# A change to a kernel

A Trainium2 kernel in raw Bass. Each change is traced through the code before it is run; then its result is given, and at the end why.

## The inputs

From the reference program:

~~~python
kernel_name = 'mk_cond_resid_d4_seqx_r8_8e6844'
~~~

The reference program's inputs, by name, type and shape:

~~~text
x: float32 [8, 128, 512]
itok_B_6_15: int32 [8]
itok_B_0_23: int32 [8]
condB_codebook: float32 [8]
itok_Bx16_0_63: int32 [8, 16]
itok_B_207_1644: int32 [8]
L0_cond_base_weight: float32 [512, 512]
L0_cond_base_bias: float32 [512]
L0_cond_lora_A_w: float32 [32, 16, 512]
L0_cond_lora_B_w: float32 [32, 512, 16]
L1_cond_W: float32 [512, 512]
L1_cond_b: float32 [512]
L1_cond_lora_As: float32 [32, 512, 16]
L1_cond_lora_Bs: float32 [32, 16, 512]
L2_cond_weight: float32 [512, 512]
L2_cond_scale_log: float32 [512, 4, 1]
L2_cond_lora_A: float32 [64, 512]
L2_cond_lora_B: float32 [512, 64]
L3_cond_Wq: float32 [4096, 512]
L3_cond_Wk: float32 [1024, 512]
L3_cond_Wv: float32 [1024, 512]
L3_cond_Wo: float32 [512, 4096]
L3_cond_q_norm_w: float32 [128]
L3_cond_k_norm_w: float32 [128]
L3_cond_k_cache: float32 [64, 32, 8, 128]
L3_cond_v_cache: float32 [64, 32, 8, 128]
~~~

## The kernel

This version passes the check below. Parts that the changes do not touch are left out, as marked.

~~~python
import math
from contextlib import ExitStack
import numpy as np
import concourse.bass as bass
from concourse import mybir
F32 = mybir.dt.float32
F32R = mybir.dt.float32r
I32 = mybir.dt.int32
ACT = mybir.ActivationFunctionType
ALU = mybir.AluOpType
AX = mybir.AxisListType
P = 128
B, T, DM = 8, 128, 512
C = DM // P
TOK = B * T
HALF = TOK // 2
R = 16
GROUPS = 4
R2 = 64
NCODE = 8
HQ, HK, D = 32, 8, 128
REP = HQ // HK
PAGES, PS, NPP = 64, 32, 16
PROW = HK * PS
L = NPP * PS
KEYS = L + T
KT = KEYS // P
KH = KEYS // 2
# ... lines 29 to 31 left out
WCHUNK = WCOLS // B
GATHER_SP = 52
EPS = 1e-6
NEG = -1e30
HD = D // 2
# ... lines 37 to 42 left out
def program(nc, x_t, ids0, ids1, codebook, table, lens, w0_t, b0, a0, bm0, w1_t, b1, a1, bm1,
            w2, scale_log, lora_a, lora_b_t, w_units, qw, kw, pages, inv_freq, out):
    with ExitStack() as ctx:
        def sb(name, shape, dt=F32):
            return ctx.enter_context(nc.sbuf_tensor(name, shape, dt))
        def sem(name):
            return ctx.enter_context(nc.semaphore(name))
        x_parts = nc.dram_tensor("x_parts", [B, P, 2, C, T], F32, kind="Internal").ap()
        rope_tabs = nc.dram_tensor("rope_tabs", [B, P, 4, D], F32, kind="Internal").ap()
        mask_rows = nc.dram_tensor("mask_rows", [B, L], F32, kind="Internal").ap()
        kv_batch = nc.dram_tensor("kv_batch", [B, NPP, D, 2, PROW], F32, kind="Internal").ap()
# ... lines 54 to 66 stand in the diff
        def sb(name, shape, dt=F32):
            return ctx.enter_context(nc.sbuf_tensor(name, shape, dt))
        def sem(name):
            return ctx.enter_context(nc.semaphore(name))
        page_ids = sb("page_ids", [1, B * NPP], I32)
        xt = sb("xt", [P, C, TOK])
        xh, xl = sb("xh", [P, C, TOK], F32R), sb("xl", [P, C, TOK], F32R)
        w_raw = sb("w_raw", [P, C, DM])
# ... lines 75 to 80 stand in the diff
        ah, al = sb("ah", [P, 2, C, P], F32R), sb("al", [P, 2, C, P], F32R)
        bh, bl = sb("bh", [P, 2, DM], F32R), sb("bl", [P, 2, DM], F32R)
        own = sb("own", [P, B, T])
        hid = sb("hid", [P, 2, HALF])
        hidh, hidl = sb("hidh", [P, 2, HALF], F32R), sb("hidl", [P, 2, HALF], F32R)
        bias = sb("bias", [P, 2, C])
        la, lbt = sb("la", [R2, DM]), sb("lbt", [R2, DM])
        slog, scale, rscale = (sb(n, [P, C * GROUPS]) for n in ("slog", "scale", "rscale"))
        euler = sb("euler", [P, C * GROUPS])
# ... lines 90 to 105 stand in the diff
        pm = [ctx.enter_context(nc.psum_tensor(f"pm{i}", [P, DM], F32)) for i in range(2)]
        ld_table = sem("ld_table")
        ld_ids, ld_w0, ld_w1, ld_w2n = sem("ld_ids"), sem("ld_w0"), sem("ld_w1"), sem("ld_w2n")
        ld_x = [sem("ld_x0"), sem("ld_x1")]
        ld_adapt = [sem("ld_adapt0"), sem("ld_adapt1")]
        ld_w2, ld_small, ld_head = sem("ld_w2"), sem("ld_small"), sem("ld_head")
        consts = sem("consts")
        pool_step = sem("pool_step")
        hi_done, lo_done = sem("hi_done"), sem("lo_done")
        hid_hi, hid_lo = sem("hid_hi"), sem("hid_lo")
        misc_done = sem("misc_done")
        misc_free = [sem("misc_free0"), sem("misc_free1")]
        chunk_done = sem("chunk_done")
        resid = sem("resid")
        xh_new, xl_new = sem("xh_new"), sem("xl_new")
        dve_step = sem("dve_step")
        weff_done, weff_hi = sem("weff_done"), sem("weff_hi")
        trig_in, trig_out = sem("trig_in"), sem("trig_out")
        codes_done, normed = sem("codes_done"), sem("normed")
        tabs_done, tabs_sent = sem("tabs_done"), [sent["tabs0"], sent["tabs1"]]
        mask_done = sem("mask_done")
        rows_done = sem("rows_done")
        GR = 6
# ... lines 129 to 134 stand in the diff
        def half(g):
            return slice((g % 2) * HALF, (g % 2 + 1) * HALF)
        block = ctx.enter_context(nc.Block())
        def gather(eng, first, last, name):
            rows = kv_batch.rearrange("b g d s n -> (b g) (d s n)")
            with eng.Fori(first, last) as n:
                page = eng.value_load(page_ids[0:1, bass.ds(n, 1)], min_val=0, max_val=PAGES - 1)
                eng.dma_start(rows[n], pages[page]).then_inc(sent[name], 16)
        def adapter_loads(eng, layer, first, last):
            a, bm = ((a0, bm0), (a1, bm1))[layer]
            for b in range(first, last):
                s = eng.value_load(ids[0:1, layer * B + b:layer * B + b + 1], min_val=0, max_val=31)
                rows = slice(b * R, (b + 1) * R)
                eng.dma_start(a_raw[rows, layer, :], a[s]).then_inc(ld_adapt[layer], 16)
                eng.dma_start(bm_raw[rows, layer, :], bm[s]).then_inc(ld_adapt[layer], 16)
        @block.sync
        def _(sp):
            sp.dma_start(ids[:, 0:B], ids0).then_inc(ld_ids, 16)
            sp.dma_start(ids[:, B:2 * B], ids1).then_inc(ld_ids, 16)
# ... lines 154 to 156 left out
            for t in range(2):
                if t == 0:
                    sp.dma_start(w_raw[:, :, :], w0_t.rearrange("(c p) o -> p c o", p=P)).then_inc(ld_w0, 16)
                sp.dma_start(xt[:, :, t * HALF:(t + 1) * HALF],
                             x_t[:, t * HALF:(t + 1) * HALF].rearrange("(c p) t -> p c t", p=P)).then_inc(ld_x[t], 16)
# ... lines 162 to 164 left out
            sp.dma_start(w2n, w2.rearrange("(k p) i -> p k i", p=P)).then_inc(ld_w2n, 16)
            adapter_loads(sp, 1, 0, B)
            sp.wait_ge(lo_done, LO["W0"])
            sp.dma_start(w_raw[:, :, :], w1_t.rearrange("(c p) o -> p c o", p=P)).then_inc(ld_w1, 16)
            sp.wait_ge(ld_table, 16)
            gather(sp, 0, GATHER_SP, "pages_sp")
            for j in range(B):
                sp.dma_start(w_first[:, j * WCHUNK:(j + 1) * WCHUNK], w_units[j]).then_inc(ld_head, 16)
            sp.wait_ge(mask_done, 1)
            sp.dma_start(mask_rows, maskb[:, :]).then_inc(sent["mask"], 16)
# ... lines 175 to 191 stand in the diff
            pool.memset(own[:, :, :], 1.0).then_inc(pool_step, 1)
            pool.memset(euler[:, :], math.e).then_inc(pool_step, 1)
            pool.wait_ge(pool_step, 3)
            pool.affine_select(out=ident[:, :], in_=ident[:, :], compare_op=ALU.not_equal, fill=1.0,
                               base=0, pattern=[[-1, P]], channel_multiplier=1).then_inc(consts, 1)
            pool.affine_select(out=own[:, :, :], in_=own[:, :, :], compare_op=ALU.is_ge, fill=0.0,
                               base=0, pattern=[[-R, B], [0, T]], channel_multiplier=1).then_inc(pool_step, 1)
            pool.wait_ge(pool_step, 4)
            pool.affine_select(out=own[:, :, :], in_=own[:, :, :], compare_op=ALU.is_ge, fill=0.0,
                               base=R - 1, pattern=[[R, B], [0, T]], channel_multiplier=-1).then_inc(consts, 1)
            pool.dma_start(slog[:, :], scale_log).then_inc(ld_small, 16)
            pool.dma_start(cb_raw[:, :], codebook.partition_broadcast(P)).then_inc(ld_small, 16)
            pool.dma_start(lens_i[:, :], lens.partition_broadcast(P)).then_inc(ld_small, 16)
            pool.dma_start(len_row_i[:, :], lens.rearrange("o b -> b o")).then_inc(ld_small, 16)
            pool.dma_start(invf[:, :], inv_freq.partition_broadcast(P)).then_inc(ld_small, 16)
            pool.dma_start(bias[:, 0, :], b0).then_inc(ld_small, 16)
            pool.dma_start(bias[:, 1, :], b1).then_inc(ld_small, 16)
            pool.dma_start(nw[:, 0, :, :].rearrange("p h d -> p (h d)"), qw.partition_broadcast(P)).then_inc(ld_small, 16)
            pool.dma_start(nw[:, 1, :, :].rearrange("p h d -> p (h d)"), kw.partition_broadcast(P)).then_inc(ld_small, 16)
            pool.iota(tok_i[:, :], pattern=[[0, 1]], base=0, channel_multiplier=1).then_inc(consts, 1)
            pool.iota(key_i[:, :], pattern=[[1, L]], base=0, channel_multiplier=0).then_inc(consts, 1)
# ... lines 213 to 216 left out
            for k in range(C):
# ... lines 218 to 222 left out
                pool.tensor_tensor(w2n[:, k, :], w2n[:, k, :], delta[:, k, :], ALU.add).then_inc(pool_step, 1)
# ... lines 224 to 230 left out
        def _(act):
            def copy(dst, src, **kw):
                return act.activation(dst, src, ACT.Copy, **kw)
            def adapters_high(layer):
                m = JOB[f"TA{layer}"]
                act.wait_ge(misc_done, m + 1)
                copy(ah[:, layer, :, :].rearrange("p c r -> p (c r)"), pm[m % 2][:, :]).then_inc(hi_done, 1)
                act.wait_ge(ld_adapt[layer], 16 * 2 * B)
                copy(bh[:, layer, :], bm_raw[:, layer, :]).then_inc(hi_done, 1)
# ... lines 240 to 242 left out
            copy(wh[:, 0, :, :], w_raw[:, :, :]).then_inc(hi_done, 1)
            act.wait_ge(ld_x[0], 16)
            copy(xh[:, :, half(0)], xt[:, :, half(0)]).then_inc(hi_done, 1)
            for k in range(C):
                m = JOB[f"D{k}"]
                act.wait_ge(misc_done, m + 1)
                copy(delta[:, k, :], pm[m % 2][:, :], scale=0.5).then_inc(misc_free[m % 2], 1)
            adapters_high(0)
            act.wait_ge(ld_x[1], 16)
            copy(xh[:, :, half(1)], xt[:, :, half(1)]).then_inc(hi_done, 1)
            def hidden_hi(g):
                m = JOB[f"H{g}"]
                act.wait_ge(misc_free[m % 2], m // 2 + 1)
                if g >= 2:
                    act.wait_ge(chunk_done, 4 * (g - 1))
                copy(hidh[:, g % 2, :], hid[:, g % 2, :]).then_inc(hid_hi, 1)
            def split_hi(g):
                act.wait_ge(chunk_done, 4 * (g + 1))
# ... lines 261 to 266 stand in the diff
                copy(wh[:, 0, :, k * P:(k + 1) * P],
                     pm[m % 2][:, :].rearrange("p (c o) -> p c o", c=C)).then_inc(weff_hi, 1)
            act.wait_ge(ld_w1, 16)
            copy(wh[:, 1, :, :], w_raw[:, :, :]).then_inc(hi_done, 1)
            hidden_hi(0)
            hidden_hi(1)
            split_hi(0)
            adapters_high(1)
# ... lines 275 to 292 stand in the diff
                copy(acc[:, b, :], pm[m % 2][:, :]).then_inc(rows_done, 1)
        @block.tensor
        def _(pe):
            pe.wait_ge(consts, 1)
# ... lines 297 to 314 left out
            def hidden(g):
                layer = g // 2
                bank = misc(f"H{g}")
                for c in range(C):
# ... lines 319 to 328 stand in the diff
                    for c in range(C):
                        mm = three(po[n % 6][:, :], wh[:, slot, c, cols], wl[:, slot, c, cols],
                                   xh[:, c, half(g)], xl[:, c, half(g)], c == 0, layer == 2 and c == C - 1)
                    return mm
                def adapter(o):
                    if o == 0:
                        pe.wait_ge(hid_hi, g + 1)
                        pe.wait_ge(hid_lo, g + 1)
# ... lines 337 to 355 stand in the diff
                pe.wait_ge(misc_free[m % 2], m // 2 + 1)
            def weff(k):
                pe.wait_ge(weff_done, k + 1)
                bank = misc(f"WT{k}")
                for c in range(C):
                    mm = pe.transpose(bank[:, c * P:(c + 1) * P], delta[:, k, c * P:(c + 1) * P], ident[:, :])
                mm.then_inc(misc_done, 1)
            def adapters_ready(layer):
                m = JOB[f"TA{layer}"]
                pe.wait_ge(hi_done, HI[f"BM{layer}"])
                pe.wait_ge(lo_done, LO[f"BM{layer}"])
# ... lines 367 to 381 left out
            def parts_ready(g):
                pe.wait_ge(xh_new, C * (g - 1))
                pe.wait_ge(xl_new, C * (g - 1))
            parts_ready(2)
            adapters_ready(1)
            hidden(2)
            weff(0)
            group(2)
            parts_ready(3)
# ... lines 391 to 405 stand in the diff
                for c in range(C):
                    mm = pe.transpose(bank[:, c * P:(c + 1) * P], xt[:, c, b * T:(b + 1) * T], ident[:, :])
                mm.then_inc(misc_done, 1)
        @block.vector
        def _(dve):
            steps = [0]
            def link(ins):
                steps[0] += 1
                ins.then_inc(dve_step, 1)
                dve.wait_ge(dve_step, steps[0])
            def low(dst, src, hi):
                return dve.tensor_tensor(dst, src, hi, ALU.subtract)
            def adapters_low(layer):
                m = JOB[f"TA{layer}"]
                dve.wait_ge(hi_done, HI[f"TA{layer}"])
                low(al[:, layer, :, :].rearrange("p c r -> p (c r)"), pm[m % 2][:, :],
                    ah[:, layer, :, :].rearrange("p c r -> p (c r)")).then_inc(misc_free[m % 2], 1)
                dve.wait_ge(hi_done, HI[f"BM{layer}"])
                low(bl[:, layer, :], bm_raw[:, layer, :], bh[:, layer, :]).then_inc(lo_done, 1)
            def hidden_mask(g):
                m = JOB[f"H{g}"]
                dve.wait_ge(misc_done, m + 1)
                if g == 0:
                    dve.wait_ge(consts, 2)
                dve.scalar_tensor_tensor(
                    out=hid[:, g % 2, :], in0=pm[m % 2][:, :], scalar=float(1 + g // 2),
                    in1=own[:, 4 * (g % 2):4 * (g % 2) + 4, :].rearrange("p b t -> p (b t)"),
                    op0=ALU.mult, op1=ALU.mult).then_inc(misc_free[m % 2], 1)
# ... lines 434 to 451 stand in the diff
            def mark(ins):
                steps[0] += 1
# ... lines 454 to 468 stand in the diff
                else:
                    dve.wait_ge(weff_done, k)
                dve.wait_ge(normed, k + 1)
                leg(qa, k, 0, ALU.is_le, 0)
                n1 = leg(qb_, k, 0, ALU.is_gt, 1)
                leg(qc, k, 2, ALU.is_le, 2)
                n2 = leg(qd, k, 2, ALU.is_gt, 3)
                n1 = join(qa, qb_, n1)
                n2 = join(qc, qd, n2)
                n1 = mask_by(qa, k, 1, ALU.is_le, n1)
                n2 = mask_by(qc, k, 1, ALU.is_gt, n2)
                leg(qe, k, 4, ALU.is_le, 4)
                n3 = leg(qf, k, 4, ALU.is_gt, 5)
                return join(qa, qc, n2), n3
            def codes_right(k, left, n3):
                scale_k = scale[:, k * GROUPS:(k + 1) * GROUPS].unsqueeze(2).broadcast_to([P, GROUPS, DM // GROUPS])
                leg(qb_, k, 6, ALU.is_le, 6)
                n2 = leg(qd, k, 6, ALU.is_gt, 7)
                n3 = join(qe, qf, n3)
                n2 = join(qb_, qd, n2)
                n3 = mask_by(qe, k, 5, ALU.is_le, n3)
                n2 = mask_by(qb_, k, 5, ALU.is_gt, n2)
                left = mask_by(qa, k, 3, ALU.is_le, left)
# ... lines 492 to 503 stand in the diff
                low(wl[:, 0, :, k * P:(k + 1) * P], pm[m % 2][:, :].rearrange("p (c o) -> p c o", c=C),
                    wh[:, 0, :, k * P:(k + 1) * P]).then_inc(misc_free[m % 2], 1)
            def codes():
                dve.wait_ge(ld_small, 16 * SMALL)
                link(dve.tensor_reduce(cb_max[:, :], cb_raw[:, :], AX.X, ALU.max, apply_absolute_value=True))
                link(dve.tensor_scalar(cb_max[:, :], cb_max[:, :], 1e-8, None, ALU.max))
                link(dve.reciprocal(cb_inv[:, :], cb_max[:, :]))
                link(dve.tensor_scalar(cb[:, :], cb_raw[:, :], cb_inv[:, 0:1], None, ALU.mult))
# ... lines 512 to 515 left out
            def angles():
# ... lines 517 to 520 left out
                dve.tensor_scalar(maskb[:, :], key_f[:, :], len_row[:, 0:1], NEG,
                                  ALU.is_ge, ALU.mult).then_inc(mask_done, 1)
# ... lines 523 to 531 left out
                dve.tensor_scalar(turn[:, :, :], ang[:, :, :], -1.0, None, ALU.mult).then_inc(trig_in, 1)
# ... lines 533 to 536 left out
            def rope_tables():
                dve.tensor_scalar(nws[:, :, 0, :], nw[:, :, 1, :], -1.0, None, ALU.mult)
                link(dve.tensor_copy(nws[:, :, 1, :], nw[:, :, 0, :]))
                dve.wait_ge(trig_out, 2)
                for b in range(B):
                    if b >= 2:
                        dve.wait_ge(tabs_sent[b % 2], 16 * (b // 2))
                    for trig, w, k in ((cosv, nw, 0), (sinv, nws, 1)):
                        last = dve.tensor_tensor(
                            tabs[:, b % 2, k::2, :].rearrange("p s (h d) -> p s h d", h=2),
                            trig[:, b, :].unsqueeze(1).unsqueeze(1).broadcast_to([P, 2, 2, HD]),
                            w[:, :, :, :], ALU.mult)
                    last.then_inc(tabs_done, 1)
            dve.wait_ge(hi_done, HI["W0"])
            low(wl[:, 0, :, :], w_raw[:, :, :], wh[:, 0, :, :]).then_inc(lo_done, 1)
            dve.wait_ge(hi_done, HI["X0"])
            low(xl[:, :, half(0)], xt[:, :, half(0)], xh[:, :, half(0)]).then_inc(lo_done, 1)
            adapters_low(0)
            dve.wait_ge(hi_done, HI["X1"])
            low(xl[:, :, half(1)], xt[:, :, half(1)], xh[:, :, half(1)]).then_inc(lo_done, 1)
            codes()
            dve.wait_ge(hi_done, HI["W1"])
            low(wl[:, 1, :, :], w_raw[:, :, :], wh[:, 1, :, :]).then_inc(lo_done, 1)
            hidden_mask(0)
            hidden_low(0)
            hidden_mask(1)
            hidden_low(1)
# ... lines 564 to 604 stand in the diff
        squares = sb("squares", [P, REP + 1, D])
        power = sb("power", [P, REP])
        root = sb("root", [P, REP])
        k_mean, k_rstd = sb("k_mean", [P, 1]), sb("k_rstd", [P, 1])
        q_scale, q_neg = sb("q_scale", [P, REP]), sb("q_neg", [P, REP])
        q1, q2, qr = (sb(n, [P, REP, D]) for n in ("q1", "q2", "qr"))
        k1, k2, kr = (sb(n, [P, D]) for n in ("k1", "k2", "kr"))
        qh, ql = sb("qh", [P, REP * T], F32R), sb("ql", [P, REP * T], F32R)
# ... lines 613 to 615 left out
        ph, pl = sb("ph", [P, KT, REP * T], F32R), sb("pl", [P, KT, REP * T], F32R)
        oh, ol = sb("oh", [P, REP * T], F32R), sb("ol", [P, REP * T], F32R)
        sc = ctx.enter_context(nc.psum_tensor("sc", [P, 4, DM], F32))
        pq = ctx.enter_context(nc.psum_tensor("pq", [P, DM], F32))
        pkv = ctx.enter_context(nc.psum_tensor("pkv", [P, DM], F32))
# ... lines 621 to 632 stand in the diff
        def head_off(u):
            return ((u // B) % 2) * WCOLS
        W0_PARTS = [(lo, min(lo + WQKV // C, WCOLS)) for lo in range(0, WCOLS, WQKV // C)]
        N_W = UNITS - B
        block = ctx.enter_context(nc.Block())
        @block.sync
# ... lines 639 to 664 stand in the diff
            def store(b):
                wait(sp, "added", REP * (UNITS - B + b + 1))
                sp.dma_start(out[b], acc[:, b, :]).then_inc(S["out_sent"], 16)
            def body(i, k_next=True, weights=True, stored=False):
                v_load(i + 1)
                if weights:
                    w_load(i + 2)
                mask_load(i + 1)
                if k_next:
                    x_load(i + 2)
                    tabs_load(i + 2)
# ... lines 676 to 693 stand in the diff
            with sp.Fori(N_W - 2, N_W + 1) as i:
                body(i, weights=False)
            with sp.Fori(N_W + 1, UNITS - 2) as i:
                body(i, weights=False, stored=True)
# ... lines 698 to 702 left out
        def _(pool):
            def normal(u):
                wait(pool, "k_sq", u + 1)
                wait(pool, "k_roped", u)
                pool.sem_inc(S["sums_seen"], 1)
                pool.tensor_scalar(k_mean[:, :], sums[:, REP:REP + 1], 1.0 / D, EPS, ALU.mult, ALU.add)\
                    .then_inc(S["stats_step"], 1)
                pool.wait_ge(S["stats_step"], 2 * u + 1)
                pool.tensor_tensor(k_rstd[:, :], k_mean[:, :], power[:, 0:1], ALU.pow).then_inc(S["k_norm"], 1)
            def q_scales(u):
                wait(pool, "q_sq", u + 1)
                wait(pool, "exp_done", REP * u)
                pool.sem_inc(S["sums_seen"], 1)
                pool.tensor_scalar(root[:, :], sums[:, 0:REP], 1.0, D * EPS, ALU.mult, ALU.add)\
                    .then_inc(S["stats_step"], 1)
                pool.wait_ge(S["stats_step"], 2 * u + 2)
                pool.tensor_tensor(q_scale[:, :], root[:, :], power[:, :], ALU.pow).then_inc(S["scales"], 1)
                pool.wait_ge(S["scales"], 2 * u + 1)
                pool.sem_inc(S["sums_seen"], 1)
                pool.tensor_scalar(q_neg[:, :], q_scale[:, :], -1.0, None, ALU.mult).then_inc(S["scales"], 1)
            def q_sum(u):
                wait(pool, "q_parts", u + 1)
                wait(pool, "q_turned", u)
                pool.tensor_tensor(qr[:, :, :], q1[:, :, :], q2[:, :, :], ALU.add).then_inc(S["q_roped"], 1)
            def k_low(u):
                wait(pool, "k_hi", u + 1)
                pool.tensor_tensor(kl[:, 0:L], k_raw[:, :], kh[:, 0:L], ALU.subtract).then_inc(S["k_lo"], 1)
# ... lines 730 to 747 left out
            pool.memset(power[:, :], -0.5).then_inc(S["ready"], 1)
            pool.wait_ge(S["ready"], 1)
# ... lines 750 to 762 left out
        def _(act):
            def copy(dst, src, **kw):
                return act.activation(dst, src, ACT.Copy, **kw)
# ... lines 766 to 776 left out
            def k_high(u):
                wait(act, "s_done", REP * u)
                act.wait_ge(S["ld_k"], 16 * (u + 1))
                copy(kh[:, 0:L], k_raw[:, :]).then_inc(S["k_hi"], 1)
            def v_high(u):
                wait(act, "o_done", u)
                act.wait_ge(S["ld_v"], 16 * (u + 1))
                copy(vh[:, 0:L // P, :], v_raw[:, :, :]).then_inc(S["v_hi"], 1)
                wait(act, "kv_done", u + 1)
                copy(vh[:, L // P, :], pkv[:, D:2 * D]).then_inc(S["vnew_hi"], 1)
            def w_high(n):
                wait(act, "kv_done", n)
                act.wait_ge(S["ld_w"], 16 * (n + 1))
                copy(w_split[:, 0, bass.ds(((n + B) % (2 * B)) * WCHUNK, WCHUNK)], w_raw_u[:, :])\
                    .then_inc(S["w_hi"], 1)
            def o_high(u):
                wait(act, "o_done", u + 1)
                wait(act, "wo_done", REP * u)
                copy(oh[:, :], py[:, :]).then_inc(S["o_hi"], 1)
            def softmax(u, h):
                n = REP * u + h + 1
                wait(act, "masked", n)
                copy(shift[:, h:h + 1], mx[:, h:h + 1], scale=q_neg[:, h:h + 1]).then_inc(S["shifted"], 1)
# ... lines 800 to 802 left out
            def p_high(u, n):
                wait(act, "p_turned", KT * u + n + 1)
                copy(ph[:, n, :], sc[:, n % 4, :]).then_inc(S["p_hi"], 1)
            def q_high(u):
                wait(act, "q_turned", u + 1)
                copy(qh[:, :], pq[:, :]).then_inc(S["q_hi"], 1)
            def new_k_high(u):
                wait(act, "k_turned", u + 1)
                copy(kh[:, L:KEYS], px[:, 0:T]).then_inc(S["kt_hi"], 1)
# ... lines 812 to 836 left out
            for lo, hi in W0_PARTS:
                copy(w_split[:, 0, lo:hi], w_first[:, lo:hi]).then_inc(S["w0_hi"], 1)
# ... lines 839 to 852 left out
        def _(pe):
# ... lines 854 to 857 left out
            def project(u, bank, lo, hi):
                off = head_off(u)
                for c in range(C):
                    if isinstance(u, int) and u == 0:
                        pe.wait_ge(S["w0_lo"], c + 1)
# ... lines 863 to 866 left out
            def project_q(u):
                pe.wait_ge(S["ld_x"], 16 * (u + 1))
                wait(pe, "w_lo", (u // B) * B + 1)
                project(u, pq[:, :], 0, REP * D).then_inc(S["q_done"], 1)
            def project_kv(u):
                wait(pe, "vnew_lo", u)
                project(u, pkv[:, 0:2 * D], REP * D, (REP + 2) * D).then_inc(S["kv_done"], 1)
# ... lines 874 to 878 left out
            def turn_k(u):
                pe.wait_ge(S["k_roped"], u + 1)
                wait(pe, "added", REP * (u - 1))
                pe.transpose(px[:, 0:T], kr[:, :], ident[:, :]).then_inc(S["k_turned"], 1)
            def score(u, h):
# ... lines 884 to 891 left out
                for s in range(2):
                    keys = slice(s * KH, (s + 1) * KH)
# ... lines 894 to 913 left out
            def output(u, h):
                if h == 0:
                    pe.wait_ge(S["o_lo"], u + 1)
                    if isinstance(u, int) and u == 0:
                        pe.wait_ge(S["w0_lo"], len(W0_PARTS))
# ... lines 919 to 964 left out
        def _(dve):
            def low(dst, src, hi):
                return dve.tensor_tensor(dst, src, hi, ALU.subtract)
            def mask_max(u, h):
                n = REP * u + h + 1
                dve.wait_ge(S["s_done"], n)
                dve.sem_inc(S["scores_seen"], 1)
                dve.tensor_tensor_reduce(
# ... lines 973 to 975 left out
                    op0=ALU.add, op1=ALU.max, accum_out=mx[:, h:h + 1]).then_inc(S["masked"], 1)
            def rope_q(u):
                dve.wait_ge(S["q_sq"], u + 1)
                dve.wait_ge(S["ld_tabs"], 16 * (u + 1))
# ... lines 980 to 987 left out
            def rope_k(u):
# ... lines 989 to 996 left out
                dve.tensor_tensor(kr[:, :], k1[:, :], k2[:, :], ALU.add).then_inc(S["k_roped"], 1)
# ... lines 998 to 1000 left out
            def o_low(u):
                dve.wait_ge(S["o_hi"], u + 1)
                low(ol[:, :], py[:, :], oh[:, :]).then_inc(S["o_lo"], 1)
            def v_new_low(u):
                dve.wait_ge(S["vnew_hi"], u + 1)
                low(vl[:, L // P, :], pkv[:, D:2 * D], vh[:, L // P, :]).then_inc(S["vnew_lo"], 1)
            def p_low(u, n):
                dve.wait_ge(S["p_hi"], KT * u + n + 1)
                low(pl[:, n, :], sc[:, n % 4, :], ph[:, n, :]).then_inc(S["p_lo"], 1)
            def q_low(u):
                dve.wait_ge(S["q_hi"], u + 1)
                low(ql[:, :], pq[:, :], qh[:, :]).then_inc(S["q_lo"], 1)
            def new_k_low(u):
                dve.wait_ge(S["kt_hi"], u + 1)
                low(kl[:, L:KEYS], px[:, 0:T], kh[:, L:KEYS]).then_inc(S["kt_lo"], 1)
            def add(u, h):
# ... lines 1017 to 1020 left out
                part = acc[:, bass.ds(u % B, 1), :].rearrange("p o n -> p (o n)")
                dve.scalar_tensor_tensor(out=part, in0=out_bank[h % 2][:, :], scalar=inv_total[:, h:h + 1],
                                         in1=part, op0=ALU.mult, op1=ALU.add).then_inc(S["added"], 1)
# ... lines 1024 to 1068 left out
def kernel(x, itok_B_6_15, itok_B_0_23, condB_codebook, itok_Bx16_0_63, itok_B_207_1644,
# ... lines 1070 to 1085 left out
    w_units = turned(np.concatenate([qkv, o], axis=2).reshape(HK, P, B, WCHUNK), 0, 2, 1, 3)
# ... lines 1087 to 1122 left out
~~~

## The check

Each version is built for the chip and then run in the instruction-level simulator with its race detector on. The run must end, and the outputs must be finite and agree with the reference within bounds. A version can fail by a data race, a semaphore race, a deadlock, NaN or inf, wrong values, a read of memory that it has not written, or a refusal by the build. The simulator fills memory that was never written with NaN and refuses most reads of bytes that still belong to an earlier tile.

## Change 1, to the kernel above

~~~diff
--- before.py
+++ after.py
@@ -54,13 +54,20 @@
         ident = sb("ident", [P, P])
         w_first = sb("w_first", [P, WCOLS])
         acc = sb("acc", [P, B, DM])
+        x_unit = sb("x_unit", [P, 2, C, T], F32R)
+        tabs_u = sb("tabs_u", [P, 4, D])
+        mask_u = sb("mask_u", [P, KEYS])
+        k_raw = sb("k_raw", [P, L])
+        v_raw = sb("v_raw", [P, L // P, D])
+        unit_bufs = (x_unit, tabs_u, mask_u, k_raw, v_raw)
+        loaded = {n: sem(n) for n in ("ld_x", "ld_tabs", "ld_mask", "ld_k", "ld_v")}
         sent = {n: sem(f"sent_{n}") for n in ("x_half0", "x_half1", "tabs0", "tabs1", "mask",
                                               "pages_sp", "pages_pool")}
-        linear_layers(nc, x_parts, rope_tabs, mask_rows, kv_batch, ident, w_first, acc, sent, x_t, ids0,
+        linear_layers(nc, x_parts, rope_tabs, mask_rows, kv_batch, ident, w_first, acc, unit_bufs, loaded, sent, x_t, ids0,
                       ids1, codebook, lens, w0_t, b0, a0, bm0, w1_t, b1, a1, bm1, w2,
                       scale_log, lora_a, lora_b_t, w_units, qw, kw, pages, table, inv_freq)
-        attention(nc, x_parts, rope_tabs, mask_rows, kv_batch, ident, w_first, acc, sent, w_units, out)
-def linear_layers(nc, x_parts, rope_tabs, mask_rows, kv_batch, ident, w_first, acc, sent, x_t, ids0, ids1,
+        attention(nc, x_parts, rope_tabs, mask_rows, kv_batch, ident, w_first, acc, unit_bufs, loaded, sent, w_units, out)
+def linear_layers(nc, x_parts, rope_tabs, mask_rows, kv_batch, ident, w_first, acc, unit_bufs, loaded, sent, x_t, ids0, ids1,
                   codebook, lens, w0_t, b0, a0, bm0, w1_t, b1, a1, bm1, w2, scale_log,
                   lora_a, lora_b_t, w_units, qw, kw, pages, table, inv_freq):
     with ExitStack() as ctx:
@@ -75,6 +82,7 @@
         wh = sb("wh", [P, 2, C, DM], F32R)
         wl = sb("wl", [P, 2, C, DM], F32R)
         ids = sb("ids", [1, 2 * B], I32)
+        x_unit, tabs_u, mask_u, k_raw, v_raw = unit_bufs
         a_raw = acc[:, 0:2, :]
         bm_raw = acc[:, 2:4, :]
         w2n = acc[:, 4:4 + C, :]
@@ -90,16 +98,17 @@
         cb_raw, cb = sb("cb_raw", [P, NCODE]), sb("cb", [P, NCODE])
         cb_max, cb_inv, thr = sb("cb_max", [P, 1]), sb("cb_inv", [P, 1]), sb("thr", [P, NCODE])
         delta = sb("delta", [P, C, DM])
-        qa, qb_, qc, qd, qe, qf = (sb(n, [P, DM]) for n in ("qa", "qb_", "qc", "qd", "qe", "qf"))
+        chosen = sb("chosen", [P, 6, DM])
+        qa, qb_, qc, qd, qe, qf = (chosen[:, n, :] for n in range(6))
         lens_i, lens_f = sb("lens_i", [P, B], I32), sb("lens_f", [P, B])
         tok_i, tok_f = sb("tok_i", [P, 1], I32), sb("tok_f", [P, 1])
         key_i, key_f = sb("key_i", [B, L], I32), sb("key_f", [B, L])
         pos = sb("pos", [P, B])
         invf = sb("invf", [P, HD])
-        ang, turn, cosv, sinv = (sb(n, [P, B, HD]) for n in ("ang", "turn", "cosv", "sinv"))
+        ang, turn, cosv, sinv = (w_raw[:, c, :].rearrange("p (b d) -> p b d", b=B) for c in range(4))
         nw = sb("nw", [P, 2, 2, HD])
         nws = sb("nws", [P, 2, 2, HD])
-        tabs = sb("tabs", [P, 2, 4, D])
+        tabs = chosen[:, 0:2, :].rearrange("p s (k d) -> p s k d", k=4)
         len_row_i, len_row = sb("len_row_i", [B, 1], I32), sb("len_row", [B, 1])
         maskb = sb("maskb", [B, L])
         po = [ctx.enter_context(nc.psum_tensor(f"po{i}", [P, DM], F32)) for i in range(6)]
@@ -129,6 +138,10 @@
         JOB = {n: m for m, n in enumerate(["D0", "D1", "D2", "D3", "TA0", "H0", "H1", "TA1", "H2", "WT0",
                                            "H3", "WT1", "WT2", "WT3"]
                                           + [f"ROWS{b}" for b in range(B)])}
+        ORDER2 = [(4, 0), (4, 1), (5, 0), (5, 1), (4, 2), (5, 2), (4, 3), (5, 3)]
+        LAYER2_PARTS = [4 * 5, 4 * 6]
+        def place(g, o):
+            return 4 * g + o if g < 4 else 16 + ORDER2.index((g, o))
         HI = {n: m + 1 for m, n in enumerate(["W0", "X0", "TA0", "BM0", "X1", "W1", "TA1", "BM1"])}
         LO = {n: m + 1 for m, n in enumerate(["W0", "X0", "BM0", "X1", "W1", "BM1"])}
         SMALL = 9
@@ -175,17 +188,27 @@
             for b in range(B):
                 sp.wait_ge(tabs_done, b + 1)
                 sp.dma_start(rope_tabs[b], tabs[:, b % 2, :, :]).then_inc(tabs_sent[b % 2], 16)
-            for b in range(B):
-                sp.wait_ge(xh_new, C * (5 + b // 4))
-                sp.wait_ge(xl_new, C * (5 + b // 4))
-                for s, part in enumerate((xh, xl)):
-                    sp.dma_start(x_parts[b, :, s], part[:, :, b * T:(b + 1) * T].bitcast(F32))\
-                        .then_inc(sent[f"x_half{b // 4}"], 16)
+            for h in range(2):
+                for b in range(h * B // 2, (h + 1) * B // 2):
+                    sp.wait_ge(xh_new, LAYER2_PARTS[h])
+                    sp.wait_ge(xl_new, LAYER2_PARTS[h])
+                    for s, part in enumerate((xh, xl)):
+                        sp.dma_start(x_parts[b, :, s], part[:, :, b * T:(b + 1) * T].bitcast(F32))\
+                            .then_inc(sent[f"x_half{h}"], 16)
+                if h == 0:
+                    sp.wait_ge(sent["mask"], 16)
+                    load_mask(sp, 0, mask_rows, mask_u).then_inc(loaded["ld_mask"], 16)
+                    for t in tabs_sent:
+                        sp.wait_ge(t, 16 * B // 2)
+                    load_tabs(sp, 0, rope_tabs, tabs_u).then_inc(loaded["ld_tabs"], 16)
+                    sp.wait_ge(sent["pages_sp"], 16 * GATHER_SP)
+                    sp.wait_ge(sent["pages_pool"], 16 * (B * NPP - GATHER_SP))
+                    load_keys(sp, 0, kv_batch, k_raw).then_inc(loaded["ld_k"], 16)
+                    load_values(sp, 0, kv_batch, v_raw).then_inc(loaded["ld_v"], 16)
+            sp.wait_ge(sent["x_half0"], 16 * B)
+            load_x(sp, 0, x_parts, x_unit).then_inc(loaded["ld_x"], 16)
             sp.wait_ge(ld_head, 16 * B)
-            sp.wait_ge(sent["mask"], 16)
-            for h in range(2):
-                sp.wait_ge(sent[f"x_half{h}"], 16 * B)
-                sp.wait_ge(tabs_sent[h], 16 * B // 2)
+            sp.wait_ge(sent["x_half1"], 16 * B)
         @block.gpsimd
         def _(pool):
             pool.memset(ident[:, :], 0.0).then_inc(pool_step, 1)
@@ -261,6 +284,11 @@
                 for c in range(C):
                     act.wait_ge(resid, 4 * g + c + 1)
                     copy(xh[:, c, half(g)], xt[:, c, half(g)]).then_inc(xh_new, 1)
+            def split_hi_2():
+                for g, o in sorted(ORDER2):
+                    act.wait_ge(chunk_done, place(g, C - 1) + 1)
+                    act.wait_ge(resid, place(g, o) + 1)
+                    copy(xh[:, o, half(g)], xt[:, o, half(g)]).then_inc(xh_new, 1)
             def weff_high(k):
                 m = JOB[f"WT{k}"]
                 act.wait_ge(misc_done, m + 1)
@@ -275,18 +303,17 @@
             hidden_hi(2)
             split_hi(1)
             weff_high(0)
+            split_hi(2)
             hidden_hi(3)
-            split_hi(2)
+            split_hi(3)
             weff_high(1)
-            split_hi(3)
             weff_high(2)
             weff_high(3)
             act.wait_ge(trig_in, 1)
             act.activation(sinv[:, :, :], ang[:, :, :], ACT.Sin).then_inc(trig_out, 1)
             act.wait_ge(trig_in, 2)
             act.activation(cosv[:, :, :], turn[:, :, :], ACT.Sin).then_inc(trig_out, 1)
-            split_hi(4)
-            split_hi(5)
+            split_hi_2()
             for b in range(B):
                 m = JOB[f"ROWS{b}"]
                 act.wait_ge(misc_done, m + 1)
@@ -319,10 +346,10 @@
                     mm = three(bank[:, :], ah[:, layer, c, :], al[:, layer, c, :],
                                xh[:, c, half(g)], xl[:, c, half(g)], c == 0, c == C - 1)
                 mm.then_inc(misc_done, 1)
-            def group(g):
+            def group(g, chunk=None):
                 layer, slot = g // 2, (g // 2) % 2
                 def base(o):
-                    n = 4 * g + o
+                    n = place(g, o)
                     if n >= 6:
                         pe.wait_ge(resid, n - 5)
                     cols = slice(o * P, (o + 1) * P)
@@ -337,19 +364,14 @@
                     cols = slice(o * P, (o + 1) * P)
                     return three(po[(4 * g + o) % 6][:, :], bh[:, layer, cols], bl[:, layer, cols],
                                  hidh[:, g % 2, :], hidl[:, g % 2, :], False, True)
+                if chunk is not None:
+                    base(chunk).then_inc(chunk_done, 1)
+                    return
                 for o in range(C):
-                    if layer == 2:
-                        if g == 4:
-                            if o == C - 1:
-                                weff(C - 1)
-                            weff_ready(o)
-                        base(o).then_inc(chunk_done, 1)
-                    else:
-                        base(o)
-                        if o >= 1:
-                            adapter(o - 1).then_inc(chunk_done, 1)
-                if layer < 2:
-                    adapter(C - 1).then_inc(chunk_done, 1)
+                    base(o)
+                    if o >= 1:
+                        adapter(o - 1).then_inc(chunk_done, 1)
+                adapter(C - 1).then_inc(chunk_done, 1)
             def weff_ready(k):
                 m = JOB[f"WT{k}"]
                 pe.wait_ge(weff_hi, k + 1)
@@ -391,15 +413,19 @@
             hidden(3)
             weff(1)
             group(3)
-            weff(2)
             parts_ready(4)
-            group(4)
-            parts_ready(5)
-            group(5)
+            for g, o in ORDER2:
+                if g == 4:
+                    if o >= 2:
+                        weff(o)
+                    weff_ready(o)
+                elif o == 0:
+                    parts_ready(5)
+                group(g, o)
             pe.wait_ge(misc_free[0], 7)
             pe.wait_ge(misc_free[1], 7)
             for b in range(B):
-                pe.wait_ge(resid, 4 * (5 + b // 4))
+                pe.wait_ge(resid, place(4 + b // 4, C - 1) + 1)
                 if b >= 2:
                     pe.wait_ge(rows_done, b - 1)
                 bank = pm[JOB[f"ROWS{b}"] % 2]
@@ -434,18 +460,24 @@
             def hidden_low(g):
                 dve.wait_ge(hid_hi, g + 1)
                 low(hidl[:, g % 2, :], hid[:, g % 2, :], hidh[:, g % 2, :]).then_inc(hid_lo, 1)
+            def residual_2():
+                for n, (g, o) in enumerate(ORDER2):
+                    dve.wait_ge(chunk_done, 17 + n)
+                    dve.tensor_tensor(xt[:, o, half(g)], po[(16 + n) % 6][:, :], xt[:, o, half(g)], ALU.add)\
+                        .then_inc(resid, 1)
+                    if n == 1:
+                        rope_tables()
+                for m, (g, o) in enumerate(sorted(ORDER2)):
+                    dve.wait_ge(xh_new, 17 + m)
+                    low(xl[:, o, half(g)], xt[:, o, half(g)], xh[:, o, half(g)]).then_inc(xl_new, 1)
             def residual(g):
                 layer = g // 2
                 for o in range(C):
                     n = 4 * g + o
                     dve.wait_ge(chunk_done, n + 1)
-                    if layer < 2:
-                        dve.scalar_tensor_tensor(out=xt[:, o, half(g)], in0=po[n % 6][:, :],
-                                                 scalar=bias[:, layer, o:o + 1], in1=xt[:, o, half(g)],
-                                                 op0=ALU.add, op1=ALU.add).then_inc(resid, 1)
-                    else:
-                        dve.tensor_tensor(xt[:, o, half(g)], po[n % 6][:, :], xt[:, o, half(g)], ALU.add)\
-                            .then_inc(resid, 1)
+                    dve.scalar_tensor_tensor(out=xt[:, o, half(g)], in0=po[n % 6][:, :],
+                                             scalar=bias[:, layer, o:o + 1], in1=xt[:, o, half(g)],
+                                             op0=ALU.add, op1=ALU.add).then_inc(resid, 1)
                 for o in range(C):
                     dve.wait_ge(xh_new, 4 * g + o + 1)
                     low(xl[:, o, half(g)], xt[:, o, half(g)], xh[:, o, half(g)]).then_inc(xl_new, 1)
@@ -454,15 +486,15 @@
                 ins.then_inc(dve_step, 1)
                 return steps[0]
             def leg(dst, k, t, keep, code):
-                return mark(dve.tensor_scalar(dst[:, :], w2n[:, k, :], thr[:, t:t + 1], cb[:, code:code + 1],
+                return mark(dve.tensor_scalar(dst, w2n[:, k, :], thr[:, t:t + 1], cb[:, code:code + 1],
                                               keep, ALU.mult))
             def mask_by(dst, k, t, keep, after):
                 dve.wait_ge(dve_step, after)
-                return mark(dve.scalar_tensor_tensor(out=dst[:, :], in0=w2n[:, k, :], scalar=thr[:, t:t + 1],
-                                                     in1=dst[:, :], op0=keep, op1=ALU.mult))
+                return mark(dve.scalar_tensor_tensor(out=dst, in0=w2n[:, k, :], scalar=thr[:, t:t + 1],
+                                                     in1=dst, op0=keep, op1=ALU.mult))
             def join(dst, other, after):
                 dve.wait_ge(dve_step, after)
-                return mark(dve.tensor_tensor(dst[:, :], dst[:, :], other[:, :], ALU.add))
+                return mark(dve.tensor_tensor(dst, dst, other, ALU.add))
             def codes_left(k):
                 if k == 0:
                     dve.wait_ge(codes_done, 1)
@@ -492,12 +524,12 @@
                 n2 = join(qe, qb_, n2)
                 n2 = mask_by(qe, k, 3, ALU.is_gt, n2)
                 dve.wait_ge(dve_step, n2)
-                link(dve.tensor_tensor(qa[:, :], qa[:, :], qe[:, :], ALU.add))
-                link(dve.tensor_tensor(qa[:, :], qa[:, :], w2n[:, k, :], ALU.subtract))
-                link(dve.tensor_tensor(qa[:, :], qa[:, :], w2n[:, k, :], ALU.add))
-                link(dve.tensor_tensor(qa[:, :].rearrange("p (g i) -> p g i", g=GROUPS),
-                                       qa[:, :].rearrange("p (g i) -> p g i", g=GROUPS), scale_k, ALU.mult))
-                dve.tensor_tensor(delta[:, k, :], delta[:, k, :], qa[:, :], ALU.add).then_inc(weff_done, 1)
+                link(dve.tensor_tensor(qa, qa, qe, ALU.add))
+                link(dve.tensor_tensor(qa, qa, w2n[:, k, :], ALU.subtract))
+                link(dve.tensor_tensor(qa, qa, w2n[:, k, :], ALU.add))
+                link(dve.tensor_tensor(qa.rearrange("p (g i) -> p g i", g=GROUPS),
+                                       qa.rearrange("p (g i) -> p g i", g=GROUPS), scale_k, ALU.mult))
+                dve.tensor_tensor(delta[:, k, :], delta[:, k, :], qa, ALU.add).then_inc(weff_done, 1)
             def weff_low(k):
                 m = JOB[f"WT{k}"]
                 dve.wait_ge(weff_hi, k + 1)
@@ -564,41 +596,49 @@
             angles()
             part = codes_left(0)
             residual(0)
+            adapters_low(1)
             codes_right(0, *part)
-            adapters_low(1)
-            part = codes_left(1)
             hidden_mask(2)
             hidden_low(2)
             residual(1)
             weff_low(0)
+            part = codes_left(1)
+            residual(2)
+            hidden_mask(3)
+            hidden_low(3)
             codes_right(1, *part)
             part = codes_left(2)
-            hidden_mask(3)
-            hidden_low(3)
-            residual(2)
+            residual(3)
+            weff_low(1)
             codes_right(2, *part)
-            weff_low(1)
             part = codes_left(3)
+            weff_low(2)
             codes_right(3, *part)
-            residual(3)
-            weff_low(2)
             weff_low(3)
-            rope_tables()
-            residual(4)
-            residual(5)
-def attention(nc, x_parts, rope_tabs, mask_rows, kv_batch, ident, w_first, acc, sent, w_units, out):
+            residual_2()
+def load_x(sp, u, x_parts, x_unit):
+    return sp.dma_start(x_unit[:, :, :, :].rearrange("p s c t -> p (s c t)").bitcast(F32),
+                        x_parts[u % B].rearrange("p s c t -> p (s c t)"))
+def load_tabs(sp, u, rope_tabs, tabs_u):
+    return sp.dma_start(tabs_u[:, :, :], rope_tabs[u % B])
+def load_mask(sp, u, mask_rows, mask_u):
+    return sp.dma_start(mask_u[:, 0:L], mask_rows[bass.ds(u % B, 1), :].partition_broadcast(P))
+def load_keys(sp, u, kv_batch, k_raw):
+    keys = kv_batch[u % B, :, :, 0].rearrange("g d (h k) -> h d g k", h=HK)[u // B]
+    return sp.dma_start(k_raw[:, :].rearrange("d (g k) -> d g k", g=NPP), keys)
+def load_values(sp, u, kv_batch, v_raw):
+    rows = kv_batch[u % B].rearrange("g (k q) s (a d) -> (g k) q s a d", q=HK // 2, a=2)
+    head = rows[:, u // (2 * B), 1, (u // B) % 2]
+    return sp.dma_start(v_raw[:, :, :], head.rearrange("(t p) d -> p t d", p=P))
+def attention(nc, x_parts, rope_tabs, mask_rows, kv_batch, ident, w_first, acc, unit_bufs, loaded, sent, w_units, out):
     with ExitStack() as ctx:
         def sb(name, shape, dt=F32):
             return ctx.enter_context(nc.sbuf_tensor(name, shape, dt))
         def sem(name):
             return ctx.enter_context(nc.semaphore(name))
         w_split = sb("w_split", [P, 2, 2 * WCOLS], F32R)
-        x_unit = sb("x_unit", [P, 2, C, T], F32R)
-        tabs_u = sb("tabs_u", [P, 4, D])
-        mask_u = sb("mask_u", [P, KEYS])
+        x_unit, tabs_u, mask_u, k_raw, v_raw = unit_bufs
         w_raw_u = sb("w_raw_u", [P, WCHUNK])
-        k_raw = sb("k_raw", [P, L])
-        v_raw = sb("v_raw", [P, L // P, D])
         kh, kl = sb("kh", [P, KEYS], F32R), sb("kl", [P, KEYS], F32R)
         vh, vl = sb("vh", [P, KT, D], F32R), sb("vl", [P, KT, D], F32R)
         sums = sb("sums", [P, REP + 1])
@@ -621,12 +661,12 @@
         px = ctx.enter_context(nc.psum_tensor("px", [P, DM], F32))
         py = ctx.enter_context(nc.psum_tensor("py", [P, DM], F32))
         out_bank = [py, px]
-        names = """w0_hi w0_lo ld_x ld_tabs ld_mask ld_w ld_k ld_v ready zeroed scores_seen sums_seen stats_step
+        names = """w0_hi w0_lo ld_w ready zeroed scores_seen sums_seen stats_step
             q_done kv_done s_done p_turned o_done q_turned k_turned wo_done
             q_sq k_sq k_hi v_hi vnew_hi w_hi shifted exp_done p_hi q_hi kt_hi o_hi
             k_norm scales k_lo v_lo w_lo q_roped masked q_parts k_parts k_roped
             inv_done o_lo vnew_lo p_lo q_lo kt_lo added out_sent""".split()
-        S = {n: sem(n) for n in names}
+        S = {n: sem(n) for n in names} | loaded
         def wait(eng, name, value):
             if not (isinstance(value, int) and value <= 0):
                 eng.wait_ge(S[name], value)
@@ -639,26 +679,20 @@
         def _(sp):
             def x_load(u):
                 wait(sp, "kv_done", u)
-                sp.dma_start(x_unit[:, :, :, :].rearrange("p s c t -> p (s c t)").bitcast(F32),
-                             x_parts[u % B].rearrange("p s c t -> p (s c t)")).then_inc(S["ld_x"], 16)
+                load_x(sp, u, x_parts, x_unit).then_inc(S["ld_x"], 16)
             def tabs_load(u):
                 wait(sp, "q_parts", u)
                 wait(sp, "k_roped", u)
-                sp.dma_start(tabs_u[:, :, :], rope_tabs[u % B]).then_inc(S["ld_tabs"], 16)
+                load_tabs(sp, u, rope_tabs, tabs_u).then_inc(S["ld_tabs"], 16)
             def mask_load(u):
                 wait(sp, "masked", REP * u)
-                sp.dma_start(mask_u[:, 0:L], mask_rows[bass.ds(u % B, 1), :].partition_broadcast(P))\
-                    .then_inc(S["ld_mask"], 16)
+                load_mask(sp, u, mask_rows, mask_u).then_inc(S["ld_mask"], 16)
             def k_load(u):
                 wait(sp, "k_lo", u)
-                sp.dma_start(k_raw[:, :].rearrange("d (g k) -> d g k", g=NPP),
-                             kv_batch[u % B, :, :, 0].rearrange("g d (h k) -> h d g k", h=HK)[u // B])\
-                    .then_inc(S["ld_k"], 16)
+                load_keys(sp, u, kv_batch, k_raw).then_inc(S["ld_k"], 16)
             def v_load(u):
                 wait(sp, "v_lo", u)
-                rows = kv_batch[u % B].rearrange("g (k q) s (a d) -> (g k) q s a d", q=HK // 2, a=2)
-                head = rows[:, u // (2 * B), 1, (u // B) % 2]
-                sp.dma_start(v_raw[:, :, :], head.rearrange("(t p) d -> p t d", p=P)).then_inc(S["ld_v"], 16)
+                load_values(sp, u, kv_batch, v_raw).then_inc(S["ld_v"], 16)
             def w_load(n):
                 sp.wait_ge(S["w_lo"], n + 1)
                 sp.dma_start(w_raw_u[:, :], w_units[n + B]).then_inc(S["ld_w"], 16)
@@ -676,18 +710,11 @@
                     k_load(i + 2)
                 if stored:
                     store(i - (UNITS - B + 1))
-            x_load(0)
-            tabs_load(0)
-            mask_load(0)
-            sp.wait_ge(sent["pages_sp"], 16 * GATHER_SP)
-            sp.wait_ge(sent["pages_pool"], 16 * (B * NPP - GATHER_SP))
-            k_load(0)
-            v_load(0)
+            w_load(0)
             x_load(1)
             tabs_load(1)
+            w_load(1)
             k_load(1)
-            w_load(0)
-            w_load(1)
             body(0)
             with sp.Fori(1, N_W - 2) as i:
                 body(i)
~~~

### Trace

1. Hunks in order.
 - `program`: `x_unit`, `tabs_u`, `mask_u`, `k_raw`, `v_raw` and five load semaphores move to the outer scope.
 - `linear_layers`: unpacks them; `chosen` replaces six tiles; `ang/turn/cosv/sinv` alias `w_raw`; `tabs` aliases `chosen[:, 0:2]`.
 - `ORDER2`, `LAYER2_PARTS` and `place` renumber the layer 2 chunks.
 - SP: x_parts stores go by half, and the unit 0 loads are issued in the first block.
 - ACT: new `split_hi_2`, reordered `split_hi`, `hidden_hi` and `weff_high`.
 - PE: `group(g, chunk)`, `weff(2)`/`weff(3)` inside the ORDER2 loop, new ROWS waits.
 - DVE: `residual_2` with `rope_tables` inside, reordered main sequence, plain APs in the leg helpers.
 - Module-level load helpers; `S = ... | loaded`; a new SP prologue in attention.

2. Space, first block. Added per partition: 4096+2048+2560+2048+2048 = 12800 bytes. Removed: four tiles of 2048 and `tabs` of 4096, 12288 in all. Growth is 512 bytes.
 - Summing printed tiles, with WCOLS = 5120 inferred from 4·6·128 + 4·512: xt/xh/xl 49152, w_raw 8192, wh/wl 32768, acc 16384, w_first 20480, ident 512, a and b splits 16384, own 4096, hid group 12288, la/lbt 4096, delta 8192, chosen 12288, keys 4096, maskb 2048, nw/nws 2048, small tiles about 1.3 KiB, unit tiles 12800.
 - The total is near 207200. The Trainium skill's SBUF page gives about 208 KiB usable, 212992, so roughly 5.7 KiB remains. Attention holds the same tiles as before, only allocated earlier.

3. Is `w_raw` dead when `angles()` writes it? Its last load, w1, is read by ACT in `copy(wh[:, 1, :, :], w_raw[:, :, :])`, which raises hi_done. DVE runs `dve.wait_ge(hi_done, HI["W1"])`, then `low(wl[:, 1, :, :], w_raw...)`, and only later `angles()`. The remaining pair is a DVE read followed by a DVE write; the Trainium skill says the next Vector op does not start until the pipe empties, and there is no read of fresh data here. ACT writes `sinv` and `cosv` only after trig_in. Shape 512 = 8·64 fits. Closed.

4. Is `chosen[:, 0:2]` free when `rope_tables` writes `tabs`? The last reader of qa is `dve.tensor_tensor(delta[:, k, :], delta[:, k, :], qa, ALU.add).then_inc(weff_done, 1)` at k=3. DVE then passes `weff_low(3)`, which waits weff_hi 4, which follows PE `weff(3)`, which waits weff_done 4. That orders it by semaphore. Reuse of each tabs slot still waits `tabs_sent`.

5. Chunk numbers. ORDER2 gives (4,0)=16, (4,1)=17, (5,0)=18, (5,1)=19, (4,2)=20, (5,2)=21, (4,3)=22, (5,3)=23. PE writes `po[n % 6]` with n from `place`; DVE reads `po[(16 + n) % 6]` in the same order. Bank reuse waits resid n-5: n=16 needs 11, n=19 needs 14, n=21 needs 16, n=22 needs 17, n=23 needs 18. Each is the release of chunk n-6.

6. Can the new PE order cycle with DVE? DVE ends `residual(3)`, `weff_low(1)`, `codes_right(2)`, `codes_left(3)`, `weff_low(2)`, `codes_right(3)`, `weff_low(3)`, `residual_2()`.
 - PE chunks 16 to 19 need resid at most 14, which is there after residual(3), plus weff 0 and 1, whose lows are done.
 - `weff(2)` needs weff_done 3 from codes_right(2). JOB WT2 is m=12, bank 0, freed by H3's `hidden_mask(3)`.
 - weff_low(2) then passes, freeing chunks 20 and 21. `weff(3)` needs weff_done 4 from codes_right(3); m=13, bank 1, was freed by weff_low(1).
 - Chunk 22 needs resid 17, the first step of residual_2, which needs only chunk_done 17. `rope_tables` waits trig_out 2; ACT reaches Sin after weff_high(3), already met. No cycle.

7. The earlier reorder. DVE `residual(2)` precedes `hidden_mask(3)`.
 - residual(2) needs chunk_done 12 from group(2), which needs weff_done 1 and hid_hi/hid_lo 3; all precede it on DVE. Its lows need ACT split_hi(2), now ahead of hidden_hi(3).
 - PE `hidden(3)` precedes `weff(1)`. weff(1) needs weff_done 2 from codes_right(1), which follows hidden_low(3); hidden_low(3) needs hidden(3) and ACT hidden_hi(3). That order holds.
 - group(3) then feeds residual(3), ACT split_hi(3) and weff_high(1). PE weff(1) was issued before group(3). No cycle.
 - The code tokens survive the interleaving, since residual, hidden_mask and low never touch qa to qf.

8. Overwrites of wh and xh. weff_high(0) writes slot 0 after split_hi(1) waited chunk_done 8, so layer 0 is finished. `split_hi_2` waits chunk_done 23 for g=4 and 24 for g=5, so every layer 2 matmul reading that half is finished before xh changes; DVE writes xl after xh_new, inheriting that order. Sorted order makes the first four increments half 0, so counts 20 and 24 in LAYER2_PARTS mean the right halves.

9. ROWS. `pe.wait_ge(resid, place(4 + b // 4, C - 1) + 1)` gives 23 and 24, covering all four columns of each half. misc_free 7 on both banks comes from WT2 and WT3. ACT's writes to acc over w2n follow its split_hi_2 waits, hence all DVE code reads.

10. SP loads. x_half0 receives 4·2·16 = 128 = 16·B before `load_x`. Mask, both tabs_sent at 64, and both page counters are waited before their loads read the DRAM tensors. x_half1 at 128 is waited before the block ends, so xh, xl and tabs have no reading DMA left when attention reuses that space. Targets and load semaphores are outer, so nothing is freed under the loads, and attention consumers still wait 16·(u+1).

11. Attention prologue. `w_load(0)` waits w_lo 1. PE's `wait(pe, "w_lo", (u // B) * B + 1)` gives 1 at u=0, and the old SP order reached w_load(0) only after kv_done 1, k_lo 1 and others, so w_lo's first step needs no w_load. `w_load(1)` waits w_lo 2 and now precedes `k_load(1)`. Could ACT sit at k_high(1) before w_high(0)? ACT's loop is left out. `body(i)` itself issues `w_load(i + 2)` before `k_load(i + 2)`, so the new order is that pattern at i = -1. Nothing printed contradicts it. x_load(1) and k_load(1) wait kv_done 1 and k_lo 1, so each load semaphore has one DMA in flight.

12. Weighing. No fault appears in the printed lines. The riskiest new access is `tabs` over qa and qb_, closed by weff_low(3)'s wait on weff_hi 4. The residual risk is the unseen ACT prologue in attention. The forecast is a pass.

Verdict before the run: it passes the check (chance of passing: 88 in 100).

### Result

The version passed the check.

## Why change 1 passed

A near version deadlocked:

~~~text
DeadlockException: Deadlock detected!
simulate(): machine quiescent with 17 timeline(s) still parked — deadlock:
  core 0 I-1313: parked on SemWait { wait: SyncWait { sync_type: semaphore, id: 135, ant_name: Some("xh_new"), wait_mode: sem_ge_imm, wait_value: Some(9), wait_reg: None }, receive_overhead_ns: 7 }
  core 0 I-1532: parked on SemWait { wait: SyncWait { sync_type: semaphore, id: 96, ant_name: Some("barrier_Pool_Activation_PE_DVE_SP_gather"), wait_mode: sem_ge_imm, wait_value: Some(4), wait_reg: None }, receive_overhead_ns: 8 }
[cut]
~~~

From that version to this one:

~~~diff
--- before.py
+++ after.py
@@ -304,8 +304,8 @@
             split_hi(1)
             weff_high(0)
+            split_hi(2)
             hidden_hi(3)
-            split_hi(2)
+            split_hi(3)
             weff_high(1)
-            split_hi(3)
             weff_high(2)
             weff_high(3)
~~~

The riskiest spot is the crossing of ACT and DVE around group 2. DVE runs `residual(2)` before `hidden_mask(3)`. The tail of `residual(2)` waits `dve.wait_ge(xh_new, 4 * g + o + 1)`, first value 9, and only ACT's `split_hi(2)` raises `xh_new` past 8. ACT's `hidden_hi(3)` waits `act.wait_ge(misc_free[m % 2], m // 2 + 1)`: H3 is job 10, so bank 0 must reach 6, which `hidden_mask(3)` supplies.

In this version ACT calls `split_hi(2)` before `hidden_hi(3)`, so DVE gets 9 to 12, reaches `hidden_mask(3)`, and frees ACT. The near version put `hidden_hi(3)` first: ACT waited for `hidden_mask(3)`, DVE stood in front of it in `residual(2)`. Its message fits: a wait on `xh_new` for 9. SP waits for 20 and 24 and PE for multiples of 4, so I-1313 is likely the first low of `residual(2)`; the message does not print its engine.

The near diff also moves `split_hi(3)` ahead of `weff_high(1)`; that move is not needed to break this cycle, though its effect alone is not run. The rule, that two in-order streams must not each wait on a later item of the other, comes from the code and the message. The pass is the simulator's.

On a chip. No chip run of this version is shown, and a pass in the simulator leaves that open.

The trace in hindsight. Step 7 decided it: "Its lows need ACT split_hi(2), now ahead of hidden_hi(3)" is the very order whose reverse deadlocked. A clause there is false: of weff_done 1 and hid_hi/hid_lo 3 it says "all precede it on DVE", but `hid_hi` is incremented on ACT by `hidden_hi(2)`; DVE only waits for it in `hidden_low(2)`, before `residual(2)`, so the conclusion stands. The same step says that group(3) feeds weff_high(1), but that call waits `misc_done` from PE `weff(1)` and only stands behind `split_hi(3)` on ACT. Step 3 cites the pipe flush without the exception that the Trainium skill's VectorE page adds, that a next op which is not held starts earlier; the order holds without it, since `hidden_low(1)`, ahead of `angles()`, waits through ACT's `hidden_hi(1)` for `hidden_mask(1)`, a DVE op later than that read. The sums, chunk numbers and semaphore counts recount correctly. Step 2 inferred WCOLS = 5120, whose line is left out; the build settles that the tiles fit. Step 11 left ACT's attention loop open; the pass settles that the new prologue does not hang in the simulator.

To carry over. When calls on one engine are reordered, check each pair of calls against the order on the other engine: here a `residual(g)` that waits for `split_hi(g)` and a `hidden_hi` that waits for a later `hidden_mask` must come in matching order on ACT and DVE.
